# A change to a kernel

A Trainium2 kernel in raw Bass for eight cores. Each change is traced through the code before it is run; then its result is given, and at the end why.

## The inputs

The reference program's inputs, by name, type and shape, before any split over the cores:

~~~text
x: float32 [2, 2048, 512]
ctx_1024: float32 [2, 77, 512]
mask_BxS2_if1: int32 [2, 77]
L0_attn_W_q: float32 [512, 512]
L0_attn_W_k: float32 [512, 512]
L0_attn_W_v: float32 [512, 512]
L0_xattn_Wq: float32 [512, 512]
L0_xattn_Wk: float32 [512, 512]
L0_xattn_Wv: float32 [512, 512]
L0_xattn_Wo: float32 [512, 512]
L0_ffn_w1: float32 [2048, 512]
L0_ffn_b1: float32 [2048]
L0_ffn_w2: float32 [512, 2048]
L0_ffn_b2: float32 [512]
L1_attn_W_q: float32 [512, 512]
L1_attn_W_k: float32 [512, 512]
L1_attn_W_v: float32 [512, 512]
L1_attn_W_o: float32 [512, 512]
L1_attn_beta_param: float32 [16]
L1_xattn_w_sim: float32 [1536]
L1_xattn_b_sim: float32 [1]
L1_xattn_W_qv: float32 [2048, 512]
L1_xattn_b_qv: float32 [512]
L1_ffn_ln_scale: float32 [512]
L1_ffn_ln_bias: float32 [512]
L1_ffn_attn_w: float32 [512, 512]
L1_ffn_attn_b: float32 [512]
L1_ffn_gate_w: float32 [8, 512]
L1_ffn_w1: float32 [8, 512, 2048]
L1_ffn_b1: float32 [8, 2048]
L1_ffn_w2: float32 [8, 2048, 512]
L1_ffn_b2: float32 [8, 512]
L1_ffn_next_w: float32 [512, 512]
L1_ffn_next_b: float32 [512]
~~~

## The kernel

This version passes the check below. Parts that the changes do not touch are left out, as marked.

~~~python
from contextlib import ExitStack
import concourse.bass as bass
from concourse import mybir
F32 = mybir.dt.float32
BF16 = mybir.dt.bfloat16
I32 = mybir.dt.int32
ALU = mybir.AluOpType
ACT = mybir.ActivationFunctionType
AX_X = mybir.AxisListType.X
P = 128
B = 2
CORES = 8
PARTS = CORES // B
S = 2048
# ... lines 15 to 17 left out
OWN = TB // PARTS
LN_EPS = 1e-5
K = 77
H = 16
DK = D // H
HC = P // DK
# ... lines 24 to 52 left out
    def sb(self, name, shape, dt=F32):
        return self.ctx.enter_context(self.nc.sbuf_tensor(f"{self.name}_{name}", shape, dt))
# ... lines 55 to 63 left out
def l0_attention(nc, d, x, own, store, q_hat, gf, x0, ffn, ffn_raw, ffn_in, ident, ones, minus_half, consts):
    with ExitStack() as ctx:
        ph = Phase(nc, ctx, "a0")
        raws = store[:, 0:7 * DC * D].rearrange("p (w c n) -> p w c n", w=7, c=DC)
        w, (wq_raw, wk, wv, wo_raw) = raws[:, 0:3], (raws[:, 3 + n] for n in range(4))
        ctxT = ph.sb("ctxT", [P, DC, K])
        mask = ph.sb("mask", [P, K], I32)
        bias32 = ph.sb("bias32", [P, 2, K])
# ... lines 72 to 141 left out
        def _(pool):
            nc.gpsimd.memset(acc, 0.0).then_inc(acc_zero, 1)
            nc.gpsimd.memset(x0.keys[:], 0.0).then_inc(keys_zero, 1)
            def causal(t, p):
                if t == CONTEXT_AT:
                    pool.wait_ge(masked_made, 1)
                    nc.gpsimd.affine_select(out=bias32[:, 0], in_=bias32[:, 0], compare_op=ALU.is_ge, fill=NEG, base=0,
                                            pattern=[[-1, K]], channel_multiplier=1).then_inc(causal_made, 1)
# ... lines 150 to 173 left out
        def _(dve):
            def normalise(t, p):
# ... lines 176 to 182 left out
                nc.vector.tensor_scalar(xn[:, p, :], x[:, t], mv[:, p, 0:1], rstd[:, p:p + 1],
                                        ALU.subtract, ALU.mult).then_inc(xn_ready, 1)
# ... lines 185 to 192 left out
            def low_x(t, p):
                reached(dve, xh_ready, t)
                freed(dve, proj, t, 3, 3)
                nc.vector.tensor_tensor(xl[:, p].rearrange("p c t -> p (c t)"), psT, xh[:, p].rearrange("p c t -> p (c t)"),
                                        ALU.subtract).then_inc(xl_ready, 1)
            def low_weights(t, p):
                for j in ((0,), (1, 2))[t] if t < 2 else ():
                    dve.wait_ge(wh_ready, j + 1)
                    nc.vector.tensor_tensor(wl[:, j], w[:, j], wh[:, j], ALU.subtract).then_inc(wl_ready, 1)
            def context(t, p):
                if t == CONTEXT_AT:
                    dve.wait_ge(mask_in, 16)
                    nc.vector.tensor_scalar(bias32[:], mask[:].unsqueeze(1).to_broadcast([P, 2, K]), 0, NEG, ALU.is_equal,
# ... lines 206 to 209 left out
                for n, raw in enumerate((wq_raw, wo_raw)):
                    if t == CONTEXT_AT + 2 + n:
                        dve.wait_ge(wqo_high, n + 1)
                        nc.vector.tensor_tensor(x0.wl[:, n], raw, x0.wh[:, n], ALU.subtract).then_inc(wqo_low, 1)
# ... lines 214 to 217 left out
        def _(act):
# ... lines 219 to 239 left out
            def context(t, p):
                if t == CONTEXT_AT:
                    act.wait_ge(k_psum, 1)
                    act.wait_ge(keys_zero, 1)
                    for g in range(HC):
                        r = slice(g * DK, (g + 1) * DK)
                        nc.scalar.activation(x0.keys[r, :, g * K:(g + 1) * K],
                                             psG[r, 0:DC * K].rearrange("p (j k) -> p j k", j=DC),
                                             ACT.Copy, scale=float(DK) ** -0.5).then_inc(k_kept, 1)
                if t == CONTEXT_AT + 1:
                    act.wait_ge(v_psum, 1)
                    nc.scalar.copy(x0.values[:].rearrange("k h n -> k (h n)"), psG[0:K]).then_inc(v_kept, 1)
# ... lines 252 to 257 left out
        def _(pe):
# ... lines 259 to 277 left out
            def context(t, p):
                if t == CONTEXT_AT:
                    pe.wait_ge(ctx_in, 16)
                    pe.wait_ge(x0_in[1], 16)
                    for j in range(DC):
                        for c in range(DC):
                            mm = nc.tensor.matmul(psG[:, j * K:(j + 1) * K], wk[:, c, j * P:(j + 1) * P], ctxT[:, c, :],
                                                  start=c == 0, stop=c == DC - 1)
                    mm.then_inc(k_psum, 1)
                if t == CONTEXT_AT + 1:
                    pe.wait_ge(x0_in[2], 16)
                    pe.wait_ge(k_kept, HC)
                    for c in range(DC):
                        mm = nc.tensor.matmul(psG[0:K], ctxT[:, c, :], wv[:, c, :], start=c == 0, stop=c == DC - 1)
# ... lines 292 to 295 left out
            nc.tensor.matmul(psG, ones[:], acc[:, 0, :], start=True, stop=False)
            nc.tensor.matmul(psG, ones[:], acc[:, 1, :], start=False, stop=True).then_inc(gf_psum, 1)
class Context:
    def __init__(self, ph):
        self.keys = ph.sb("keys", [P, DC, HC * K])
        self.values = ph.sb("values", [K, H, DK])
        self.bias = ph.sb("bias", [P, 2, K], BF16)
# ... lines 303 to 313 left out
def l0_cross_attention(nc, d, x, q_hat, gf, x0, ffn, ident, identb, ones, minus_half, eps, consts):
    with ExitStack() as ctx:
        ph = Phase(nc, ctx, "x0")
# ... lines 317 to 326 left out
        probs = ph.sb("probs", [P, 2, H, K])
# ... lines 328 to 330 left out
        pT = ph.sb("pT", [K, 2, HC, P])
# ... lines 332 to 344 left out
        psS = lambda j: ps[:, 2 + j % 2, 0:HC * K].rearrange("t (n k) -> t n k", n=HC)
        psW = psY[:, 0:2]
        psP = lambda g: ps[0:K, 4 + g % 2]
# ... lines 348 to 388 left out
        def _(dve):
# ... lines 390 to 399 left out
            def normalise(t, p):
                reached(dve, rstd_ready, t)
                freed(dve, xnT_psum, t)
                nc.vector.tensor_scalar(xn[:, p, :], x[:, t], mv[:, p, 0:1], rstd[:, p:p + 1],
                                        ALU.subtract, ALU.mult).then_inc(xn_ready, 1)
            def low_xn(t, p):
                reached(dve, xh_ready, t)
                freed(dve, qT_psum, t)
                nc.vector.tensor_tensor(xl[:, p].rearrange(flat), psT, xh[:, p].rearrange(flat),
                                        ALU.subtract).then_inc(xl_ready, 1)
            def tops(chunks):
                def stage(t, p):
                    for j in chunks:
                        reached(dve, scores, t, j + 1, DC)
                        freed(dve, exp_ready, t, j + 1, DC)
                        nc.vector.tensor_reduce(ntop[:, p, j * HC:(j + 1) * HC], psS(j), AX_X, ALU.max,
                                                negate=True).then_inc(top_ready, 1)
                return stage
            def divide(half):
                def stage(t, p):
                    heads = slice(half * H // 2, (half + 1) * H // 2)
# ... lines 421 to 423 left out
                    nc.vector.tensor_tensor(probs[:, p, heads], probs[:, p, heads],
                                            inv[:, p, heads].unsqueeze(2).to_broadcast([P, H // 2, K]),
                                            ALU.mult).then_inc(probs_ready, 1)
                return stage
            def low_a(t, p):
                reached(dve, ah_ready, t)
                freed(dve, y_psum, t)
                nc.vector.tensor_tensor(al[:, p].rearrange(flat), psV, ah[:, p].rearrange(flat),
                                        ALU.subtract).then_inc(al_ready, 1)
# ... lines 433 to 463 left out
            def new_normalise(t, p):
                reached(dve, root_ready, t, 2, ROOTS)
                freed(dve, integers_ready, t, back=1)
                nc.vector.tensor_scalar(new_xn[:], x[:, t], new_mv[:, p, 0:1], new_rs[:, p, 1:2],
                                        ALU.subtract, ALU.mult).then_inc(new_xn_ready, 1)
# ... lines 469 to 494 left out
        def _(act):
# ... lines 496 to 499 left out
            def exponentials(chunks):
                def stage(t, p):
                    for j in chunks:
# ... lines 503 to 505 left out
                        for n in range(HC):
                            h = j * HC + n
                            e = nc.scalar.activation(probs[:, p, h], psS(j)[:, n], ACT.Exp, bias=ntop[:, p, h:h + 1],
# ... lines 509 to 542 left out
        def _(pe):
# ... lines 544 to 567 left out
            def score(chunks):
                def stage(t, p):
                    if 0 in chunks:
                        reached(pe, qT_ready, t)
                    for j in chunks:
# ... lines 573 to 576 left out
                        mask = x0.bias[:, 0 if t == 0 else 1].unsqueeze(1).to_broadcast([P, HC, K])
                        nc.tensor.matmul(psS(j), identb[:], mask, start=True, stop=False)
                        nc.tensor.matmul(psS(j), qT[:, p, j, :], x0.keys[:, j].rearrange("p (n k) -> p n k", n=HC),
# ... lines 580 to 608 left out
            def weight_sum(t, p):
                if t == MEAN_AT:
                    pe.wait_ge(sum_ready, 1)
                    pe.wait_ge(x_added, MEAN_AT - 4)
                    nc.tensor.matmul(psW, ones[:], sum1[:], start=True, stop=True).then_inc(sum_psum, 1)
# ... lines 614 to 633 left out
def l0_ffn(nc, d, x, ffn, inf, attn_in, ident, identb, ones, minus_half, eps, consts):
    with ExitStack() as ctx:
        ph = Phase(nc, ctx, "f0")
# ... lines 637 to 679 left out
        def _(pool):
# ... lines 681 to 706 left out
            def split_weights(t, p):
# ... lines 708 to 711 left out
                nc.gpsimd.tensor_tensor(inf.wl[:, n, c], inf.raw[:, n, c], inf.wh[:, n, c], ALU.subtract).then_inc(wl_made, 1)
# ... lines 713 to 733 left out
        def _(dve):
# ... lines 735 to 741 left out
            def normalise(t, p):
                reached(dve, rs_own, t, 2, 6)
                freed(dve, qx_ready, t)
                nc.vector.tensor_scalar(xn[:, p, :], x[:, t + EARLY], mv[:, p, 0:1], rs[:, p, 1:2],
                                        ALU.subtract, ALU.mult).then_inc(xn_ready, 1)
# ... lines 747 to 767 left out
            def bias(t, p):
# ... lines 769 to 771 left out
                for n in range(4):
                    reached(dve, h_psum, t, n + 1, 4)
                    cols = slice(n * D, (n + 1) * D)
# ... lines 775 to 849 left out
                        mm = nc.tensor.transpose(psU[n][:, c * P:(c + 1) * P],
                                                 qh[:, p, (8 * n + c) * P:(8 * n + c + 1) * P], identb[:])
                    mm.then_inc(qhT_psum, 1)
            def up(t, p):
                reached(pe, qxT_ready, t)
                for n in range(4):
                    freed(pe, h_biased, t, n + 1, 4, back=1)
                    for c in range(DC):
                        mm = nc.tensor.matmul(psH(n), qxT[:, p, c, :], ffn.up(c)[:, n * D:(n + 1) * D],
                                              start=c == 0, stop=c == DC - 1)
                    mm.then_inc(h_psum, 1)
            def down(t, p):
                freed(pe, x_added, t, back=1)
                for c in range(FC):
                    if c % 8 == 0:
                        reached(pe, qhT_ready, t, c // 8 + 1, 2)
                    mm = nc.tensor.matmul(psY, qhT[:, p, c, :], ffn.down(c), start=c == 0, stop=c == FC - 1)
                mm.then_inc(y_psum, 1)
            run_stages(pe, [(2, up), (4, down), (1, turn_x), (3, turn_h)])
SEG = 64
class Infini:
    def __init__(self, ph, store, raw, raw_in):
        self.raw, self.raw_in = raw, raw_in
        self.wh = ph.sb("wh", [P, 4, DC, D], BF16)
        self.wl = ph.sb("wl", [P, 4, DC, D], BF16)
        self.beta = ph.sb("beta", [P, H])
        self.rest = ph.sb("rest", [P, H])
        self.mine = ph.sb("mine", [P, PARTS])
        self.causal = ph.sb("causal", [P, SEG])
        self.memory = ph.sb("memory", [P, DC, HC * (DK + 1)])
        self.vd = ph.sb("vd", [P, 2, H, DK + 1])
        self.kdiag_flat = store[:, 4 * F:5 * F]
        self.kdiag = self.kdiag_flat.rearrange("p (b c s g t) -> p b c s g t", b=2, c=DC, s=2, g=2)
        self.vpair_flat = store[:, 3 * F:7 * F].rearrange("p (b n) -> p b n", b=2)[:, :, 0:2 * H * (DK + 1)]
        self.vpair = self.vpair_flat.rearrange("p b (s j n k) -> p b s j n k", s=2, j=H // 2, n=2)
        self.loaded = ph.sem("loaded")
        self.store = store
    def room(self, u):
        return self.store[:, u * F:(u + 1) * F]
class Late:
    def __init__(self, ph, inf, ffn):
        self.ctxT = ph.sb("ctxT", [P, DC, K])
        self.wsim = ph.sb("wsim", [P, 3, DC])
        self.bsim = ph.sb("bsim", [P, 1])
        self.norm = ph.sb("norm", [P, 2, DC])
        self.attn_bias = ph.sb("attn_bias", [P, DC])
        self.g = ph.sb("g", [P, DC, K])
        self.gh = ph.sb("gh", [P, DC, K], BF16)
# ... lines 898 to 903 stand in the diff
        self.inner_l = ph.sb("inner_l", [P, DC, D], BF16)
# ... lines 905 to 913 stand in the diff
def l1_attention(nc, d, x, own, inf, late, ident, identb, ones, minus_half, eps, consts):
    with ExitStack() as ctx:
        ph = Phase(nc, ctx, "a1")
        wh, wl, kdiag, vpair, memory, vd = inf.wh, inf.wl, inf.kdiag, inf.vpair, inf.memory, inf.vd
        beta, rest, causal, mine = inf.beta, inf.rest, inf.causal, inf.mine
        WQ, WK, WV, WO = range(4)
        score = inf.room(0).rearrange("p (b n k) -> p b n k", b=2, n=H)
        expo, relu = (inf.room(1)[:, n * 2 * D:(n + 1) * 2 * D].rearrange("p (w c s t) -> p w c s t", w=2, c=DC, s=2)
                      for n in range(2))
        pT = inf.room(2)[:, 0:2 * D].rearrange("p (g n t) -> p g n t", g=2, n=4)
        sk = inf.room(2)[:, 2 * D:4 * D].rearrange("p (b n) -> p b n", b=2)
        xn = ph.sb("xn", [P, 2, D])
        xh = ph.sb("xh", [P, 2, DC, P], BF16)
        xl = ph.sb("xl", [P, 2, DC, P], BF16)
        ah = ph.sb("ah", [P, 2, DC, P], BF16)
        al = ph.sb("al", [P, 2, DC, P], BF16)
        stats = ph.sb("stats", [P, 2, 6])
        mv = ph.sb("mv", [P, 2, 2])
        rs = ph.sb("rs", [P, 2, 4])
        minus_one = ph.sb("minus_one", [P, 1])
        new_stats = ph.sb("new_stats", [P, 2, 6])
        new_mv = ph.sb("new_mv", [P, 2, 2])
        new_rs = ph.sb("new_rs", [P, 2, 4])
        new_h, new_l = (inf.store[:, u * F + 2 * D + P:u * F + 3 * D + P].bitcast(BF16)
                        .rearrange("p (b c t) -> p b c t", b=2, c=DC) for u in (3, 5))
        mask = ph.sb("mask", [P, SEG], BF16)
        qT = ph.sb("qT", [P, 2, DC, P])
        skq = ph.sb("skq", [P, 2, DC, 4, SEG])
        v = ph.sb("v", [P, 2, D])
        den = ph.sb("den", [P, 2, H])
        rden = ph.sb("rden", [P, 2, H])
        rden_b = ph.sb("rden_b", [P, 2, H])
        v_prev = ph.sb("v_prev", [P, D])
        picked = ph.sb("picked", [P, D])
        from_memory = ph.sb("from_memory", [P, 2, D])
        top = ph.sb("top", [P, 2, H])
        inv = ph.sb("inv", [P, 2, H])
        inv_r = ph.sb("inv_r", [P, 2, H])
        a = ph.sb("a", [P, 2, D])
        ps = ph.banks()
        psT, psA, psB = ps[:, 0], ps[:, 1], ps[:, 2]
        psS = ps[:, 3:5].rearrange("p b n -> p (b n)")
        psNew = ps[:, 5]
        psSim, psRow, psBias = ps[:, 5, 0:K], ps[:, 5, P:P + K], ps[:, 5, 2 * P:2 * P + DC]
        psP = ps[:, 3:5, 0:H * (DK + 1) // 2].rearrange("p r (c n k) -> p r c n k", c=DC, n=2)
        psM = (ps[:, 6:8].rearrange("p b (c n) -> p (b c) n", c=2)[:, :, 0:HC * (DK + 1)]
               .rearrange("p c (g n) -> p c g n", g=HC))
        names = ("stats_done mv_ready rs_ready one_made mask_made xn_ready xnT_psum xh_ready xl_ready q_psum q_expo q_relu "
# ... lines 962 to 976 left out
        rows = [slice(0, SEG), slice(SEG, P)]
# ... lines 978 to 990 left out
        def _(sp):
            sp.dma_start(late.ctxT[:], d["ctxT"]).then_inc(late.small_in, 16)
            sp.dma_start(late.wsim[:], d["w_sim"]).then_inc(late.small_in, 16)
            sp.dma_start(late.bsim[:], d["b_sim"]).then_inc(late.small_in, 16)
            sp.dma_start(late.norm[:], d["ln"]).then_inc(late.small_in, 16)
            sp.dma_start(late.attn_bias[:], d["b_f1a"]).then_inc(late.small_in, 16)
            sp.dma_start(late.raw_w, d["w_x1_2"]).then_inc(late.w2_in, 16)
            sp.dma_start(late.raw_inner, d["w_f1a"]).then_inc(late.inner_in, 16)
            sp.wait_ge(late.w2_low, DC)
            sp.dma_start(late.raw_w, d["w_x1_1"]).then_inc(late.w1_in, 16)
        @block.gpsimd
        def _(pool):
            def low_context():
                pool.wait_ge(late.gh_ready, 1)
                nc.gpsimd.tensor_tensor(late.gl[:], late.g[:], late.gh[:], ALU.subtract).then_inc(late.gl_ready, 1)
            def low_w2(c):
                pool.wait_ge(late.w2_high, c + 1)
                nc.gpsimd.tensor_tensor(late.w2l[:, c], late.raw_w[:, c], late.w2h[:, c],
                                        ALU.subtract).then_inc(late.w2_low, 1)
            def layernorm_scale(t, p):
                reached(pool, mv_ready, t)
                freed(pool, xn_ready, t)
                steps = [(rs[:, p, 0:1], mv[:, p, 1:2], eps[:], ALU.add),
                         (rs[:, p, 1:2], rs[:, p, 0:1], minus_half[:, 0:1], ALU.pow),
                         (rs[:, p, 2:3], mv[:, p, 0:1], rs[:, p, 1:2], ALU.mult),
                         (rs[:, p, 3:4], rs[:, p, 2:3], minus_one[:], ALU.mult)]
                for n, (to, a, b, op) in enumerate(steps):
                    if n:
                        reached(pool, rs_ready, t, n, 4)
                    nc.gpsimd.tensor_tensor(to, a, b, op).then_inc(rs_ready, 1)
            def new_scale(t, p):
                reached(pool, new_mv_ready, t)
                freed(pool, new_ready, t)
                steps = [(new_rs[:, p, 0:1], new_mv[:, p, 1:2], eps[:], ALU.add),
                         (new_rs[:, p, 1:2], new_rs[:, p, 0:1], minus_half[:, 0:1], ALU.pow),
                         (new_rs[:, p, 2:3], new_mv[:, p, 0:1], new_rs[:, p, 1:2], ALU.mult),
                         (new_rs[:, p, 3:4], new_rs[:, p, 2:3], minus_one[:], ALU.mult)]
                for n, (to, a, b, op) in enumerate(steps):
                    if n:
                        reached(pool, new_rs_ready, t, n, 4)
                    nc.gpsimd.tensor_tensor(to, a, b, op).then_inc(new_rs_ready, 1)
            def choose(t, p):
                if t == TB - 1:
                    return
                part, k = divmod(t, OWN)
                weight = mine[:, part:part + 1]
                reached(pool, x_added, t)
                if part == 0:
                    nc.gpsimd.tensor_scalar(own[:, k], x[:, t], weight, None, ALU.mult).then_inc(chosen, 1)
                else:
                    reached(pool, chosen, t - 1)
                    nc.gpsimd.tensor_scalar(picked[:], x[:, t], weight, None, ALU.mult).then_inc(picked_ready, 1)
                    reached(pool, picked_ready, t - OWN)
                    nc.gpsimd.tensor_tensor(own[:, k], own[:, k], picked[:], ALU.add).then_inc(chosen, 1)
            nc.gpsimd.memset(minus_one[:], -1.0).then_inc(one_made, 1)
            nc.gpsimd.tensor_copy(mask[:], causal[:]).then_inc(mask_made, 1)
            pool.wait_ge(one_made, 1)
            pool.wait_ge(inf.loaded, 32)
            run_stages(pool, [(6, choose), (6, new_scale), (0, layernorm_scale), (4, once(low_context)),
                              (6, each(low_w2))])
        @block.vector
        def _(dve):
            def context_weights():
                dve.wait_ge(late.small_in, late.SMALL)
                for c in range(DC):
                    nc.vector.tensor_scalar(late.wide[:, c], ones[:], late.wsim[:, 1, c:c + 1], None,
                                            ALU.mult).then_inc(late.wide_ready, 1)
# ... lines 1058 to 1065 stand in the diff
            def new_statistics(t, p):
                reached(dve, x_added, t)
                nc.vector.bn_stats(new_stats[:, p, :], x[:, t]).then_inc(new_stats_done, 1)
                reached(dve, new_stats_done, t)
                freed(dve, new_rs_ready, t, 3, 4)
                carry_wait(nc, dve, consts)
                nc.vector.bn_aggr(new_mv[:, p, :], new_stats[:, p, :]).then_inc(new_mv_ready, 1)
            def low_new(t, p):
                reached(dve, new_high, t)
                freed(dve, sim_psum, t)
                flat = "p c t -> p (c t)"
                nc.vector.tensor_tensor(new_l[:, p].rearrange(flat), psNew, new_h[:, p].rearrange(flat),
                                        ALU.subtract).then_inc(new_low, 1)
            def sim_tops(t, p):
                reached(dve, sim_psum, t)
                nc.vector.tensor_reduce(late.ntop[:, t:t + 1], psSim, AX_X, ALU.max, negate=True).then_inc(sim_top, 1)
            def low_inner(c):
                dve.wait_ge(late.inner_high, c + 1)
                nc.vector.scalar_tensor_tensor(out=late.inner_l[:, c], in0=late.raw_inner[:, c],
                                               scalar=late.norm[:, 0, c:c + 1], in1=late.inner_h[:, c],
                                               op0=ALU.mult, op1=ALU.subtract).then_inc(late.inner_low, 1)
            def statistics(t, p):
                nc.vector.bn_stats(stats[:, p, :], x[:, t]).then_inc(stats_done, 1)
                reached(dve, stats_done, t)
                freed(dve, rs_ready, t, 3, 4)
                carry_wait(nc, dve, consts)
                nc.vector.bn_aggr(mv[:, p, :], stats[:, p, :]).then_inc(mv_ready, 1)
            def low_xn(t, p):
                reached(dve, xh_ready, t)
                freed(dve, v_psum, t)
                flat = "p c t -> p (c t)"
                nc.vector.tensor_tensor(xl[:, p].rearrange(flat), psT, xh[:, p].rearrange(flat),
                                        ALU.subtract).then_inc(xl_ready, 1)
            def low_a(t, p):
                reached(dve, ah_ready, t)
                freed(dve, y_psum, t)
                flat = "p c t -> p (c t)"
                nc.vector.tensor_tensor(al[:, p].rearrange(flat), psT, ah[:, p].rearrange(flat),
                                        ALU.subtract).then_inc(al_ready, 1)
            def sigma_q(t, p):
                reached(dve, q_relu, t)
                freed(dve, readout, t, 2, 2)
                for s in range(2):
                    nc.vector.scalar_tensor_tensor(out=skq[:, p, :, 3 * s], in0=expo[:, 0, :, s], scalar=1.0,
                                                   in1=relu[:, 0, :, s], op0=ALU.min, op1=ALU.add).then_inc(sq_ready, 1)
            def sigma_k(t, p):
                reached(dve, k_relu, t)
                freed(dve, skT_psum, t)
                nc.vector.scalar_tensor_tensor(out=skq[:, p, :, 1:3], in0=expo[:, 1], scalar=1.0, in1=relu[:, 1],
                                               op0=ALU.min, op1=ALU.add).then_inc(sk_ready, 1)
            def read_memory(s):
                def stage(t, p):
# ... lines 1118 to 1130 left out
                    nc.vector.tensor_tensor(vd[here, p, :, 0:DK], heads(v[here, p]), heads(v_prev[here]),
                                            ALU.subtract).then_inc(vd_ready, 1)
# ... lines 1133 to 1138 left out
            def remember(s):
                def stage(t, p):
                    reached(dve, u_psum, t, s + 1, 2)
                    for g in range(HC):
                        r = slice(g * DK, (g + 1) * DK)
# ... lines 1144 to 1146 left out
            def shift(t, p):
                reached(dve, scores, t)
                freed(dve, shifted, t)
                masked = psS.rearrange("t (n k) -> t n k", n=H)
# ... lines 1151 to 1153 left out
                nc.vector.tensor_tensor(score[:, p], masked, top[:, p].unsqueeze(2).to_broadcast([P, H, SEG]),
                                        ALU.subtract).then_inc(shifted, 1)
# ... lines 1156 to 1184 left out
        def _(act):
# ... lines 1186 to 1213 left out
            def keep_pT(t, p):
                for g in range(2):
                    reached(act, pT_psum, t, g + 1, 2)
                    nc.scalar.copy(pT[:, g].rearrange(flat), psS[:, g * 512:(g + 1) * 512]).then_inc(pT_ready, 1)
# ... lines 1218 to 1225 left out
            def keep_k(t, p):
# ... lines 1227 to 1232 left out
                for g in range(HC):
                    r = slice(g * DK, (g + 1) * DK)
# ... lines 1235 to 1247 left out
            def high_context():
                act.wait_ge(late.g_ready, DC)
                nc.scalar.copy(late.gh[:], late.g[:]).then_inc(late.gh_ready, 1)
            def high_inner(c):
                act.wait_ge(late.inner_in, 16)
                nc.scalar.activation(late.inner_h[:, c], late.raw_inner[:, c], ACT.Copy,
                                     scale=late.norm[:, 0, c:c + 1]).then_inc(late.inner_high, 1)
            def high_w2(c):
                act.wait_ge(late.w2_in, 16)
                nc.scalar.copy(late.w2h[:, c], late.raw_w[:, c]).then_inc(late.w2_high, 1)
            act.wait_ge(inf.loaded, 32)
            nc.scalar.activation(beta[:], beta[:], ACT.Sigmoid).then_inc(beta_made, 1)
            act.wait_ge(beta_made, 1)
            nc.scalar.activation(rest[:].rearrange("p (r c n) -> p r c n", r=2, c=DC),
                                 beta[:].rearrange("p (c r n) -> p r c n", r=2, c=DC), ACT.Copy, scale=-1.0, bias=1.0).then_inc(beta_made, 1)
            run_stages(act, [(3, keep_sk), (5, high_a), (4, exponentials), (2, keep_q), (4, keep_pT), (1, high_xn),
                             (6, new_normalise), (2, keep_k), (6, high_new), (2, keep_v), (0, normalise), (3, once(high_context)), (5, each(high_w2)),
                             (9, each(high_inner))])
        @block.tensor
        def _(pe):
            def turn_a(t, p):
                reached(pe, a_ready, t)
                freed(pe, sk_kept, t, back=-2)
                freed(pe, al_ready, t, back=1)
                for c in range(DC):
                    mm = nc.tensor.transpose(psT[:, c * P:(c + 1) * P], a[:, p, c * P:(c + 1) * P], ident[:])
                mm.then_inc(aT_psum, 1)
            def turn_xn(t, p):
                reached(pe, xn_ready, t)
                freed(pe, al_ready, t, back=4)
                freed(pe, sk_kept, t, back=2)
                freed(pe, xl_ready, t, back=1)
                for c in range(DC):
                    mm = nc.tensor.transpose(psT[:, c * P:(c + 1) * P], xn[:, p, c * P:(c + 1) * P], ident[:])
                mm.then_inc(xnT_psum, 1)
            def turn_sk(t, p):
                reached(pe, sk_ready, t)
                freed(pe, xl_ready, t, back=-1)
                freed(pe, al_ready, t, back=3)
                freed(pe, sk_kept, t, back=1)
                for c in range(DC):
                    mm = nc.tensor.transpose(psT[:, c * P:(c + 1) * P], skq[:, p, c, 1:3], ident[:])
                mm.then_inc(skT_psum, 1)
            def turn_new(t, p):
                reached(pe, new_ready, t)
                if t == 0:
                    pe.wait_ge(late.bias_ready, 1)
                freed(pe, sim_top, t, back=1)
                for c in range(DC):
                    mm = nc.tensor.transpose(psNew[:, c * P:(c + 1) * P], x[:, t, c * P:(c + 1) * P], ident[:])
                mm.then_inc(newT_psum, 1)
            def similarity(t, p):
# ... lines 1300 to 1306 stand in the diff
                mm.then_inc(sim_psum, 1)
            def common_row():
                pe.wait_ge(late.wide_ready, DC)
                for c in range(DC):
                    mm = nc.tensor.matmul(psRow, late.wide[:, c], late.ctxT[:, c], start=c == 0, stop=c == DC - 1)
                mm.then_inc(late.crow_psum, 1)
            def inner_bias():
                pe.wait_ge(late.crow_ready, 1)
                pe.wait_ge(late.inner_in, 16)
                for j in range(DC):
                    for c in range(DC):
                        mm = nc.tensor.matmul(psBias[:, j:j + 1], late.raw_inner[:, c, j * P:(j + 1) * P],
                                              late.norm[:, 1, c:c + 1], start=c == 0, stop=c == DC - 1)
                    mm.then_inc(late.bias_psum, 1)
            def read_memory(s):
                def stage(t, p):
                    reached(pe, sq_ready, t, 2, 2)
                    if s == 0:
                        freed(pe, m_ready, t, 2 * HC, 2 * HC, back=1)
                    else:
                        reached(pe, m_ready, t, HC, 2 * HC)
                    for c in range(DC):
                        mm = nc.tensor.matmul(psM[:, c].rearrange("p g n -> p (g n)"),
                                              skq[:, p, c, 2 * s:2 * s + 2], memory[:, c], start=True, stop=True)
                    mm.then_inc(readout, 1)
                return stage
            def sum_update(s):
                def stage(t, p):
                    r = rows[s]
                    reached(pe, sk_kept, t)
                    reached(pe, vd_ready, t, s + 1, 2)
                    reached(pe, fm_ready, t, s + 1, 2)
                    for h in range(H):
                        c, g = divmod(h, HC)
                        mm = nc.tensor.matmul(psM[g * DK:(g + 1) * DK, c, g], sk[r, p, h * DK:(h + 1) * DK],
                                              vd[r, p, h], start=True, stop=True)
                    mm.then_inc(u_psum, 1)
                return stage
            def out_projection(t, p):
                reached(pe, al_ready, t)
                freed(pe, k_read, t, 4, 4, back=-3)
                passes = [(ah, wh), (al, wh), (ah, wl)]
                for n, (s, w) in enumerate(passes):
                    for c in range(DC):
                        mm = nc.tensor.matmul(psB, s[:, p, c, :], w[:, WO, c, :], start=n + c == 0,
                                              stop=n == 2 and c == DC - 1)
                mm.then_inc(y_psum, 1)
            def turned_projection(bank, weight, t, p):
# ... lines 1355 to 1375 left out
            def local_scores(t, p):
# ... lines 1377 to 1380 left out
                for b in range(2):
                    nc.tensor.matmul(psS[:, b * 512:(b + 1) * 512], identb[:],
                                     mask[:].unsqueeze(1).to_broadcast([P, H // 2, SEG]), start=True, stop=False)
                for c in range(DC):
                    for half, r in enumerate(rows):
                        for s in range(2):
                            mm = nc.tensor.matmul(psS[rows[s], (half * DC + c) * P:(half * DC + c + 1) * P],
                                                  qT[r, p, c, rows[s]], kdiag[r, p, c, s], start=False, stop=c == DC - 1)
                mm.then_inc(scores, 1)
            def turn_probs(t, p):
                reached(pe, e_ready, t)
                pairs = score[:, p].rearrange("t (j n) k -> t j (n k)", n=2)
                for g in range(2):
                    for n in range(4):
                        mm = nc.tensor.transpose(psS[:, (4 * g + n) * P:(4 * g + n + 1) * P], pairs[:, 4 * g + n], ident[:])
# ... lines 1396 to 1420 left out
def l1_context_and_ffn(nc, d, x, own, out, stored, inf, late, ident, ones, minus_half, eps, consts):
    flat = "p c t -> p (c t)"
    INNER_STEPS = 6
    with ExitStack() as ctx:
        ph = Phase(nc, ctx, "l1")
# ... lines 1426 to 1443 left out
        ctx_rows = ph.sb("ctx_rows", [K, D])
        expo = ph.sb("expo", [P, OWN, K])
        total = ph.sb("total", [P, OWN])
        inv = ph.sb("inv", [P, OWN])
        probs = ph.sb("probs", [P, 2, K])
        pT = ph.sb("pT", [K, OWN, P])
# ... lines 1450 to 1460 left out
        xL, xs, last = x[:, 0:OWN], x[:, OWN:2 * OWN], x[:, 14:16]
# ... lines 1462 to 1466 left out
        psT, psS, psH, psP, psM = (lambda p: ps[:, p]), ps[:, 2, 0:K], ps[:, 3], ps[0:K, 7, 0:P], ps[:, 3]
        psC = ps[:, 3, 0:DC]
        psW = ps[0:K, 4]
# ... lines 1470 to 1499 left out
        def _(sp):
# ... lines 1501 to 1509 left out
            sp.wait_ge(late.cw_psum, 1)
# ... lines 1511 to 1519 left out
        def _(pool):
# ... lines 1521 to 1532 left out
            def low_next(c):
                pool.wait_ge(next_high, c + 1)
                tt(next_l[:, c], next_raw[:, c], next_h[:, c], ALU.subtract).then_inc(next_low, 1)
            def low_first(g):
                pool.wait_ge(wh_ready, g + 1)
                tt(wl[:, g].rearrange("p w c t -> p (w c t)"), raw[:, g], wh[:, g].rearrange("p w c t -> p (w c t)"),
                   ALU.subtract).then_inc(wl_ready, 1)
# ... lines 1540 to 1580 left out
            for t in range(OWN):
                pool.wait_ge(last_ready, t + 1)
                tt(own[:, t], own[:, t], last[:, t % 2], ALU.add).then_inc(x_added, 1)
        @block.vector
        def _(dve):
# ... lines 1586 to 1592 left out
            def low_xn(t, p):
                reached(dve, xh_ready, t)
                nc.vector.tensor_tensor(xl[:, t].rearrange(flat), psT(p), xh[:, t].rearrange(flat),
                                        ALU.subtract).then_inc(xl_ready, 1)
            def tops(t, p):
                reached(dve, sim_psum, t)
                nc.vector.tensor_reduce(ntop[:, t:t + 1], psS, AX_X, ALU.max, negate=True).then_inc(top_ready, 1)
# ... lines 1600 to 1618 left out
            def low_scaled_weights(c):
                dve.wait_ge(wch_ready, c + 1)
                nc.vector.tensor_tensor(wcl[:, c], wc[:, c % 2], wch[:, c], ALU.subtract).then_inc(wcl_ready, 1)
# ... lines 1622 to 1632 left out
            def low_z(k, p):
                reached(dve, zh_ready, k)
                own_freed(dve, z_used, k)
                nc.vector.tensor_tensor(zl[:, p].rearrange(flat), z[:, p], zh[:, p].rearrange(flat),
                                        ALU.subtract).then_inc(zl_ready, 1)
# ... lines 1638 to 1647 left out
            def inner_normalise(k, p):
                reached(dve, root_ready, k, 2, INNER_STEPS)
                nc.vector.tensor_scalar(xL[:, k], own[:, k], own_mv[:, p, 0:1], roots[:, p, 1:2],
                                        ALU.subtract, ALU.mult).then_inc(xL_ready, 1)
# ... lines 1652 to 1654 left out
            def low_xs(k, p):
                reached(dve, xsh_ready, k)
                own_freed(dve, a_psum, k)
                nc.vector.tensor_tensor(xsl[:, p].rearrange(flat), psT(p), xsh[:, p].rearrange(flat),
                                        ALU.subtract).then_inc(xsl_ready, 1)
            def low_a(k, p):
                reached(dve, ah_ready, k, DC, DC)
                for c in range(DC):
                    nc.vector.scalar_tensor_tensor(out=xal[:, c, k], in0=psX(p)[:, c * P:(c + 1) * P],
                                                   scalar=late.inner_bias[:, c:c + 1], in1=xah[:, c, k],
                                                   op0=ALU.add, op1=ALU.subtract).then_inc(al_ready, 1)
            def low_weights(g):
                r = g % RING
                dve.wait_ge(wh_ready, g + 1)
                nc.vector.tensor_tensor(wl[:, r].rearrange("p w c t -> p (w c t)"), raw[:, r],
                                        wh[:, r].rearrange("p w c t -> p (w c t)"), ALU.subtract).then_inc(wl_ready, 1)
            def result(e):
                for j in range(DC):
                    dve.wait_ge(eh_ready, e * DC + j + 1)
                    nc.vector.scalar_tensor_tensor(out=el[:, j], in0=psE(j), scalar=b2[:, e, j:j + 1], in1=eh[:, j],
                                                   op0=ALU.add, op1=ALU.subtract).then_inc(el_ready, 1)
            def last_bias_add(e, n):
                dve.wait_ge(n_psum, e * TE + n + 1)
                at_least(dve, x_added, e * TE + n - 1)
                nc.vector.tensor_tensor(last[:, n % 2], psN(n), last_bias[:], ALU.add).then_inc(biased, 1)
# ... lines 1680 to 1721 left out
            for g in range(UNITS):
# ... lines 1723 to 1726 left out
                nc.vector.tensor_tensor(hl[:, g % 2], hid[:, g % 2], hh[:, g % 2], ALU.subtract).then_inc(hl_ready, 1)
# ... lines 1728 to 1735 left out
        def _(act):
# ... lines 1737 to 1752 left out
            def exponentials(k, p):
                reached(act, top_ready, k)
                nc.scalar.activation(expo[:, k], psS, ACT.Exp, bias=ntop[:, k:k + 1],
# ... lines 1756 to 1760 left out
            def keep_context():
                act.wait_ge(late.cw_psum, 1)
                nc.scalar.copy(late.cw1, psW).then_inc(late.cw_kept, 1)
# ... lines 1764 to 1790 left out
            def last_gelu(e, n):
                act.wait_ge(biased, e * TE + n + 1)
                nc.scalar.activation(last[:, n % 2], last[:, n % 2], ACT.Gelu).then_inc(last_ready, 1)
# ... lines 1794 to 1806 left out
            keep_pT(0, 0)
            exponentials(2, 0)
            keep_pT(1, 1)
            high_z(0, 0)
            exponentials(3, 1)
            keep_pT(2, 0)
            high_z(1, 1)
            keep_pT(3, 1)
            high_scaled_weights(0)
            high_scaled_weights(1)
            high_z(2, 0)
            high_z(3, 1)
            high_scaled_weights(2)
            high_scaled_weights(3)
            for g in range(FIRST):
                high_weights(g)
            run_stages(act, [(2, high_xs), (3, high_a)], OWN)
            act.wait_ge(v_in, 48)
            for g in range(UNITS):
                e, f = divmod(g, FC)
                if g + FIRST < UNITS:
                    high_weights(g + FIRST)
                if g < DC:
                    high_next(g)
                act.wait_ge(h_psum, g + 1)
                at_least(act, hl_ready, g - 1)
                nc.scalar.activation(hid[:, g % 2], psU(g), ACT.Gelu, bias=b1[:, e, f:f + 1]).then_inc(gelu_done, 1)
                act.wait_ge(gelu_done, g + 1)
                at_least(act, used, g - 1)
                nc.scalar.copy(hh[:, g % 2], hid[:, g % 2]).then_inc(hh_ready, 1)
                if e and f == 0:
                    result(e - 1)
                for n in after(e, f):
                    last_gelu(e - 1, n)
            result(LE - 1)
            for n in range(TE):
                last_gelu(LE - 1, n)
        @block.tensor
        def _(pe):
            def turn(bank, tile):
                for c in range(DC):
                    mm = nc.tensor.transpose(bank[:, c * P:(c + 1) * P], tile[:, c * P:(c + 1) * P], ident[:])
                return mm
            def turn_xn(t, p):
                reached(pe, xn_ready, t)
                own_freed(pe, xl_ready, t)
                turn(psT(p), own_n[:, t]).then_inc(xnT_psum, 1)
            def similarity(t, p):
# ... lines 1855 to 1861 stand in the diff
                mm.then_inc(sim_psum, 1)
            def context_w1(c):
                if c == 0:
                    pe.wait_ge(late.w1_in, 16)
                mm = nc.tensor.matmul(psW, late.ctxT[:, c], late.raw_w[:, c], start=c == 0, stop=c == DC - 1)
                if c == DC - 1:
                    mm.then_inc(late.cw_psum, 1)
            def weighted_sums():
                pe.wait_ge(w_ready, 1)
                for t in range(TB):
                    g = t % HC
                    mm = nc.tensor.matmul(psM[g * DK:(g + 1) * DK], weights[:, t], x[:, t], start=t < HC,
                                          stop=t >= TB - HC)
                mm.then_inc(mean_psum, 1)
            def mean():
                pe.wait_ge(sums_ready, 1)
                pe.wait_ge(rsum_ready, 1)
                for c in range(DC):
                    mm = nc.tensor.matmul(psC[:, c:c + 1], sums[:, c * P:(c + 1) * P], col[:, 5:6], start=True, stop=True)
                mm.then_inc(hc_psum, 1)
            def turn_probs(k, p):
                reached(pe, probs_ready, k)
                own_freed(pe, pT_ready, k, back=1)
                nc.tensor.transpose(psP, probs[:, p], ident[:]).then_inc(pT_psum, 1)
            def context_means(k, p):
                if k == 0:
                    pe.wait_ge(rows_in, 16)
                    pe.wait_ge(hc_ready, 1)
                reached(pe, pT_ready, k)
                own_freed(pe, z_ready, k, back=1)
                for c in range(DC):
                    mm = nc.tensor.matmul(psH[:, c * P:(c + 1) * P], ctx_rows[:, c * P:(c + 1) * P], pT[:, k],
                                          start=True, stop=True)
                mm.then_inc(hq_psum, 1)
            def project_context(k, p):
                if k == 0:
                    pe.wait_ge(late.cw_kept, 1)
                if k == OWN - 1:
                    pe.wait_ge(pT_ready, OWN)
                nc.tensor.matmul(psY(k), pT[:, k], late.cw1, start=True, stop=False)
                reached(pe, zl_ready, k)
                for s, w in [(zh, late.w2h), (zl, late.w2h), (zh, late.w2l)]:
                    for c in range(DC):
                        mm = nc.tensor.matmul(psY(k), s[:, p, c], w[:, c], start=False, stop=False)
                mm.then_inc(z_used, 1)
            def project(k, p):
                for c in range(DC):
# ... lines 1909 to 1916 left out
            def inner(k, p):
# ... lines 1918 to 1923 left out
                for j in range(DC):
                    columns = slice(j * P, (j + 1) * P)
# ... lines 1926 to 1930 left out
            def up(g):
# ... lines 1932 to 1935 left out
                tokens = slice(e * TE, (e + 1) * TE)
# ... lines 1937 to 1995 left out
def build(nc, d, out):
    with ExitStack() as ctx:
        ph = Phase(nc, ctx, "all")
# ... lines 1999 to 2001 left out
        ones = ph.sb("ones", [P, P])
# ... lines 2003 to 2009 left out
        with nc.Block() as block:
            @block.gpsimd
            def _(pool):
                nc.gpsimd.memset(ident[:], 0.0).then_inc(made, 1)
                nc.gpsimd.memset(ones[:], 1.0).then_inc(made, 1)
# ... lines 2015 to 2021 left out
        with ExitStack() as ctx2:
# ... lines 2023 to 2029 left out
            with ExitStack() as ctx3:
# ... lines 2031 to 2034 left out
                l0_attention(nc, d, x, own, store, q_hat, gf, x0, ffn, ffn_raw, ffn_in, ident, ones, minus_half, consts)
                l0_cross_attention(nc, d, x, q_hat, gf, x0, ffn, ident, identb, ones, minus_half, eps, consts)
            inf = Infini(ph, store, attn_raw, attn_in)
            l0_ffn(nc, d, x, ffn, inf, attn_in, ident, identb, ones, minus_half, eps, consts)
            late = Late(ph, inf, ffn)
            l1_attention(nc, d, x, own, inf, late, ident, identb, ones, minus_half, eps, consts)
            l1_context_and_ffn(nc, d, x, own, out, stored, inf, late, ident, ones, minus_half, eps, consts)
def layouts(i, core):
    import numpy as np
    b, part = divmod(core, PARTS)
    experts = slice(part * LE, (part + 1) * LE)
# ... lines 2046 to 2092 left out
~~~

## The check

Each version is built for the chip and then run in the instruction-level simulator with its race detector on. The run must end, and the outputs must be finite and agree with the reference within bounds. A version can fail by a data race, a semaphore race, a deadlock, NaN or inf, wrong values, a read of memory that it has not written, or a refusal by the build. The simulator fills memory that was never written with NaN and refuses most reads of bytes that still belong to an earlier tile.

## Change 1, to the kernel above

~~~diff
--- before.py
+++ after.py
@@ -898,6 +898,8 @@
         self.gl = ph.sb("gl", [P, DC, K], BF16)
         self.crow = ph.sb("crow", [P, K])
         self.ntop = ph.sb("ntop", [P, TB])
+        self.parts = ph.sb("parts", [3 * 32, K], BF16)
+        self.first_rows = ph.sb("first_rows", [3 * 32, P], BF16)
         self.wide = ph.sb("wide", [P, DC, P])
         self.cw1 = self.wide[0:K].rearrange("p c n -> p (c n)")
         self.inner_h = ph.sb("inner_h", [P, DC, D], BF16)
@@ -905,9 +907,9 @@
         self.inner_bias = ph.sb("inner_bias", [P, DC])
         self.w2h, self.w2l = (ffn.first[:, n].rearrange("p (c n) -> p c n", c=DC) for n in range(2))
         self.raw_w, self.raw_inner = (inf.room(u).rearrange("p (c n) -> p c n", c=DC) for u in (6, 7))
-        names = ("small_in w1_in w2_in inner_in wide_ready g_ready gh_ready gl_ready crow_psum crow_ready cw_psum cw_kept "
+        names = ("rows_zero rows_made crow_part small_in w1_in w2_in inner_in wide_ready g_ready gh_ready gl_ready crow_psum crow_ready cw_psum cw_kept "
                  "bias_psum bias_ready inner_high inner_low w2_high w2_low").split()
-        (self.small_in, self.w1_in, self.w2_in, self.inner_in, self.wide_ready, self.g_ready, self.gh_ready,
+        (self.rows_zero, self.rows_made, self.crow_part, self.small_in, self.w1_in, self.w2_in, self.inner_in, self.wide_ready, self.g_ready, self.gh_ready,
          self.gl_ready, self.crow_psum, self.crow_ready, self.cw_psum, self.cw_kept, self.bias_psum, self.bias_ready,
          self.inner_high, self.inner_low, self.w2_high, self.w2_low) = (ph.sem(n) for n in names)
         self.SMALL = 5 * 16
@@ -1058,8 +1060,26 @@
                     nc.vector.tensor_scalar(late.g[:, c], late.ctxT[:, c], late.wsim[:, 2, c:c + 1],
                                             late.wsim[:, 0, c:c + 1], ALU.mult, ALU.add).then_inc(late.g_ready, 1)
             def common_row():
+                crow, parts = late.crow, late.parts
+                middle, last = slice(32, 64), slice(64, 96)
+                nc.vector.memset(late.first_rows[:], 0.0).then_inc(late.rows_zero, 1)
+                dve.wait_ge(late.rows_zero, 1)
+                for n in range(3):
+                    nc.vector.memset(late.first_rows[32 * n:32 * n + 1], 1.0).then_inc(late.rows_made, 1)
                 dve.wait_ge(late.crow_psum, 1)
-                nc.vector.tensor_scalar(late.crow[:], psRow, late.bsim[:], None, ALU.add).then_inc(late.crow_ready, 1)
+                nc.vector.tensor_scalar(crow[:], psRow, late.bsim[:], None, ALU.add).then_inc(late.crow_ready, 1)
+                dve.wait_ge(late.crow_ready, 1)
+                nc.vector.tensor_copy(parts[:], crow[0:96]).then_inc(late.crow_part, 1)
+                dve.wait_ge(late.crow_part, 1)
+                nc.vector.tensor_tensor(crow[middle], crow[middle], parts[middle], ALU.subtract).then_inc(late.crow_part, 1)
+                nc.vector.tensor_tensor(crow[last], crow[last], parts[last], ALU.subtract).then_inc(late.crow_part, 1)
+                dve.wait_ge(late.crow_part, 3)
+                nc.vector.tensor_copy(parts[middle], crow[middle]).then_inc(late.crow_part, 1)
+                nc.vector.tensor_copy(parts[last], crow[last]).then_inc(late.crow_part, 1)
+                dve.wait_ge(late.crow_part, 5)
+                nc.vector.tensor_tensor(crow[last], crow[last], parts[last], ALU.subtract).then_inc(late.crow_part, 1)
+                dve.wait_ge(late.crow_part, 6)
+                nc.vector.tensor_copy(parts[last], crow[last]).then_inc(late.crow_part, 1)
             def inner_bias():
                 dve.wait_ge(late.bias_psum, DC)
                 nc.vector.tensor_tensor(late.inner_bias[:], psBias, late.attn_bias[:], ALU.add).then_inc(late.bias_ready, 1)
@@ -1300,7 +1320,9 @@
                 reached(pe, new_low, t)
                 if t == 0:
                     pe.wait_ge(late.gl_ready, 1)
-                nc.tensor.matmul(psSim, ones[0:1], late.crow[0:1], start=True, stop=False)
+                    pe.wait_ge(late.rows_made, 3)
+                    pe.wait_ge(late.crow_part, 7)
+                nc.tensor.matmul(psSim, late.first_rows[:], late.parts[:], start=True, stop=False)
                 for n, (s, w) in enumerate([(new_h, late.gh), (new_l, late.gh), (new_h, late.gl)]):
                     for c in range(DC):
                         mm = nc.tensor.matmul(psSim, s[:, p, c], w[:, c], start=False, stop=n == 2 and c == DC - 1)
@@ -1855,7 +1877,7 @@
                 reached(pe, xl_ready, t)
                 own_freed(pe, top_ready, t, back=1)
                 own_freed(pe, exp_ready, t, back=1)
-                nc.tensor.matmul(psS, ones[0:1], late.crow[0:1], start=True, stop=False)
+                nc.tensor.matmul(psS, late.first_rows[:], late.parts[:], start=True, stop=False)
                 for n, (s, w) in enumerate([(xh[:, t], late.gh), (xl[:, t], late.gh), (xh[:, t], late.gl)]):
                     for c in range(DC):
                         mm = nc.tensor.matmul(psS, s[:, c], w[:, c], start=False, stop=n == 2 and c == DC - 1)
~~~

### Trace

1. The hunks, in order.
   - Hunk 1 adds two SBUF tensors to `Late`: `parts` [96, 77] bf16 and `first_rows` [96, 128] bf16.
   - Hunk 2 adds three semaphores, `rows_zero`, `rows_made` and `crow_part`, in the name string and in the tuple.
   - Hunk 3 rewrites the Vector engine's `common_row`. It adds four memsets and, after the bias add, seven further instructions' worth of splitting on `crow` and `parts`, with `crow` now changed in rows 32 to 95.
   - Hunk 4 (PE `similarity`, first attention phase) adds two waits at `t == 0` and changes the first matmul's operands from fp32 `ones[0:1]`, `crow[0:1]` to the new bf16 pair. Output `psSim`, bank 5, columns 0 to 76.
   - Hunk 5 (PE `similarity`, last phase) makes the same operand change. Output `psS`, bank 2.

2. Hunk 1, shapes and space. Per partition `parts` takes 77 × 2 = 154 bytes and `first_rows` 128 × 2 = 256 bytes, so 410 bytes before padding. The sizes of `store`, `x`, `ffn` and several other tensors are in left-out lines, so no total can be formed. Growth is small. Does the 154-byte row leave the following fp32 `wide` misaligned? The Trainium skill's SBUF page asks only that an operand start at a multiple of its element size; allocator padding decides the address. `first_rows` adds 256, itself a multiple of 4, so only the padding after `parts` matters. That padding is not printed, and no printed line shows a misplacement.

3. Hunk 2, unpacking. The string now reads `rows_zero rows_made crow_part small_in ...` and the tuple begins `self.rows_zero, self.rows_made, self.crow_part, self.small_in`. The old remainder is 18 names in both, in the same order, so 21 names meet 21 targets. No semaphore changes meaning. The total number of semaphores is spread over left-out name lists and cannot be counted; three more are added.

4. Hunk 3, `first_rows`. `memset(late.first_rows[:], 0.0)` increments `rows_zero` to 1, and `dve.wait_ge(late.rows_zero, 1)` stands before the loop. The loop writes rows 0:1, 32:33 and 64:65 with 1.0, and `rows_made` reaches 3. Those start partitions are 0, 32 and 64. The overlapping writes are separated by the wait, and the three one-row writes are disjoint. Every row 0 to 95 is written, 93 rows being zero.

5. Hunk 3, the value in `crow`. PE's `common_row` multiplies `late.wide[:, c]` by `late.ctxT[:, c]`. Each `wide[:, c]` is `ones` times one scalar per contraction partition, so its 128 columns are equal and all 128 rows of `psRow` are equal. `late.bsim[:]` is a [P, 1] scalar. Could rows 32 and 64 differ from row 0 because `bsim` differs by partition? Its host layout is in left-out lines. The declaration is [P, 1] for one similarity bias, and the earlier code read only row 0, so that line stays unconfirmed. The DMA fills all 128 partitions from `d["b_sim"]`, whose shape must match; a replicated scalar is what such a shape carries.

6. Hunk 3, the splitting, by hand. Let r be the common row.
   - `tensor_scalar(crow[:] ...)` sets `crow_ready` to 1; the Vector engine waits for it.
   - `tensor_copy(parts[:], crow[0:96])`: all 96 rows hold h = bf16(r); `crow_part` 1, waited.
   - Subtractions on `middle` and `last`: `crow` rows 32 to 95 hold r − h; `crow_part` 2 and 3, then wait for 3.
   - Copies: `parts` rows 32 to 95 hold m = bf16(r − h); `crow_part` 4 and 5, then wait for 5.
   - Subtraction on `last`: rows 64 to 95 hold r − h − m; 6, waited.
   - Copy on `last`: `parts` rows 64 to 95 hold l; 7.
   
   Rows 0, 32 and 64 are h, m, l, and h + m + l is r to about 24 bits. The order of refinement is right.

7. Are the hazards inside that sequence all covered? The second pair's copies overwrite `parts[middle]` and `parts[last]`, which the subtractions read; `wait_ge(late.crow_part, 3)` closes that. The read of `crow` written by the subtraction is covered by the same wait. `parts[last]` is read after the wait for 5, and `crow[last]` after the wait for 6. In the unwaited pairs the rows are 32 to 63 against 64 to 95, disjoint. The Vector queue is strict FIFO, as the Trainium skill's PSUM page states. Each threshold 1, 3, 5, 6 equals the total issued so far, so it can be met only when all of them have completed.

8. Operand legality on the Vector engine. The skill's VectorE page warns of a hang after an instruction with two SBUF tensor inputs in different quadrants. The inputs here are `crow[middle]`, `parts[middle]` (both at 32) and `crow[last]`, `parts[last]` (both at 64). Neither is such an instruction. The fp32 minus bf16 form writes fp32, in place on identical addresses with one stream order. No PSUM operand appears except `psRow`, the single one in the bias add.

9. Does changing `crow` spoil another reader? Both printed readers, `late.crow[0:1]` in the two `similarity` functions, are replaced. PE's `inner_bias` waits on `crow_ready` only to know that `psRow` in bank 5 has been read before it writes `psBias` there; the bias add still carries that increment, and the new instructions do not touch bank 5.

10. Hunk 4, the waits. At `t == 0` PE waits `rows_made` ≥ 3 and `crow_part` ≥ 7, each equal to its final count, with increments from one engine only. Could they block for ever? The Vector chain needs `crow_psum`, from PE's `common_row`. PE's `turn_new(0)` already waits `bias_ready`, which comes from `psBias` matmuls that need `crow_ready`, so PE's `common_row` precedes `similarity(0)`. The new Vector instructions wait only on their own engine. The stage list placing Vector's `common_row` is left out, but all its steps are straight-line after `crow_ready`; no new wait on PE is inserted. No cycle arises.

11. Hunk 4, the matmul. Stationary `first_rows` [96, 128] and moving `parts` [96, 77], both bf16 from partition 0, give [128, 77] fp32, matching `psSim`. Contraction of 96 fits the 128 rows. Each output row t is the sum over k of `first_rows[k, t] * parts[k]`, that is h + m + l; the other 93 rows add 0 times a finite number, since all were written in step 6. `start=True` sits on this first matmul, as before, and the twelve that follow accumulate with `start=False`. The data were read as bf16 without any new rounding.

12. Hunk 5. PE already passed both waits in the earlier phase, and no printed line writes `parts` or `first_rows` afterwards. `cw1` aliases `wide`, not these tensors, so `late.cw1` being filled does not disturb them. Shape and flags match `psS`, [128, 77] in bank 2, and the group continues with `start=False`.

13. Weighing. The riskiest new access is PE's read of `parts`, rewritten in rows 64 to 95 three times; `pe.wait_ge(late.crow_part, 7)` closes it, and `rows_made` ≥ 3 closes `first_rows`. What remains is the unprinted space total against 410 bytes, the unprinted semaphore total, and the replication of `b_sim`. None shows a fault in the printed lines, so the forecast is a pass.

Verdict before the run: it passes the check (chance of passing: 88 in 100).

### Result

The version passed the check. It also gave the right result on a Trainium2 chip.

## Why change 1 passed

A near version failed with a data race:

~~~text
RaceCondition: Serialization hazard (Pool instruction with Q7 core 0 writing SBUF partitions 32-47 then Pool instruction with Q7 core 2 writing SBUF partitions 32-47): the earlier instruction is Pool instruction #422 and engine Pool is only synchronized with Pool instructions through #420 when the current instruction issues; two Q7 cores both reading, or both writing, the same 16 SBUF partitions at the same time can corrupt data and hang the Pool engine (seen on trn2 hardware). Make the Pool engine wait for the earlier instruction's completion before it issues the current one.
Earlier instruction:
[cut]
~~~

From that version to this one:

~~~diff
--- before.py
+++ after.py
@@ -1047,8 +1047,4 @@
             nc.gpsimd.memset(minus_one[:], -1.0).then_inc(one_made, 1)
             nc.gpsimd.tensor_copy(mask[:], causal[:]).then_inc(mask_made, 1)
-            nc.gpsimd.memset(late.first_rows[:], 0.0).then_inc(late.rows_zero, 1)
-            pool.wait_ge(late.rows_zero, 1)
-            for n in range(3):
-                nc.gpsimd.memset(late.first_rows[32 * n:32 * n + 1], 1.0).then_inc(late.rows_made, 1)
             pool.wait_ge(one_made, 1)
             pool.wait_ge(inf.loaded, 32)
@@ -1067,4 +1063,8 @@
                 crow, parts = late.crow, late.parts
                 middle, last = slice(32, 64), slice(64, 96)
+                nc.vector.memset(late.first_rows[:], 0.0).then_inc(late.rows_zero, 1)
+                dve.wait_ge(late.rows_zero, 1)
+                for n in range(3):
+                    nc.vector.memset(late.first_rows[32 * n:32 * n + 1], 1.0).then_inc(late.rows_made, 1)
                 dve.wait_ge(late.crow_psum, 1)
                 nc.vector.tensor_scalar(crow[:], psRow, late.bsim[:], None, ALU.add).then_inc(late.crow_ready, 1)
~~~

The place that could most easily have broken is the set-up of `first_rows`: one memset over 96 partitions, then one-row memsets at 0, 32 and 64. Here all four run on the Vector engine. `dve.wait_ge(late.rows_zero, 1)` orders the zeros before the ones, and `pe.wait_ge(late.rows_made, 3)` orders the ones before the matmul reads them.

The near version put the same lines on Pool, where the Q7 cores are counted from the operand's start partition. `late.first_rows[32:33]` gives core 0 the group 32-47; a Pool instruction starting at partition 0 gives that group to core 2. Nothing on Pool waited for `rows_made`, so the message finds Pool synchronized only through #420. Counted in order, #420 is likely the 96-row memset and #422 the memset of row 32. The later instruction is cut off; it is likely the first full-height Pool operation of the stages, such as the first `tensor_tensor` of `layernorm_scale`.

The move to Vector leaves no Pool instruction starting at 32 or 64 in this set-up. The GPSIMD page gives the background: consecutive Pool instructions are no barrier between cores.

The trace in hindsight. The forecast was right. Steps 4 and 13 decided it: the `rows_zero` wait and the `rows_made` wait close `first_rows`. Neither step asked what the choice of engine prevents, which is where the near version failed.

Step 13 is false in "rewritten in rows 64 to 95 three times": `parts[last]` is written three times, so rewritten twice. Step 10 is false in "all its steps are straight-line after `crow_ready`": the four memsets and the wait on `rows_zero` stand before the wait on `crow_psum` and the bias add. They wait only on the Vector engine's own work, so its conclusion that no cycle arises still holds.

Step 5 guessed that `b_sim` is replicated. Steps 2 and 3 left the space and semaphore totals open because their lines are left out, and step 10 did not see where Vector's `common_row` is staged. The pass settles that the build fits, that the run ends and that the values stay within bounds; it does not separately prove the replication.

To carry over. When small memsets at start partitions such as 32 or 64 are added to an engine's set-up, check whether that engine is Pool. If it is, a Pool wait on their completion or an explicit drain must precede the next Pool instruction in which another core writes the same 16 partitions.
